# A change to a kernel

A Trainium2 kernel in Tile for eight cores. Each change is traced through the code before it is run; then its result is given, and at the end why.

## The kernel

This version passes the check below.

~~~python
import concourse.bass as bass
from concourse import mybir
from concourse.libnrt import (
    PhysicalAddress,
    get_dma_mask_from_physical,
    logical_to_physical_core_id,
)
from concourse.masks import make_identity
ALL8 = ("core_a", "core_b", "hbm")
BF = mybir.dt.bfloat16
F32 = mybir.dt.float32
ACT = mybir.ActivationFunctionType
ALU = mybir.AluOpType
AX = mybir.AxisListType
EPS = 1e-5
def input_shard_spec():
    return {"x": (ALL8, None, None), "ctx_1024": (ALL8, None, None)}
def gather_and_store(tc, out, mine, landing):
    nc = tc.nc
    with tc.collective(replica_groups=[list(range(8))], shared_outs=[landing[:]], sems=1) as cc:
        (recv,) = cc.sems
        for arm in tc.SwitchCoreId([mybir.EngineType.Pool]):
            rank = arm.logical % 8
            base = arm.logical - rank
            phys = [logical_to_physical_core_id(base + r, arm.node_id_4, trn_type="TRN2") for r in range(8)]
            root = phys[0]
            if rank == 0:
                total = 2 * sum(bin(get_dma_mask_from_physical(p, root)).count("1") for p in phys[1:])
                cc.wait_entry_barrier(synchronizes=[landing[:]])
                cc.wait_inc(recv, total, acquire=[landing[:]])
            else:
                pa = PhysicalAddress.from_phys(root, node_id=arm.node_id_4)
                for h in range(2):
                    cc.remote_dma(
                        landing[:, rank - 1, h * 128:(h + 1) * 128], mine[h * 64:(h + 1) * 64, :],
                        remote_sem=recv, pid=pa.pnc, routing_id=pa.rid,
                        dma_engine_mask=get_dma_mask_from_physical(arm.pa.phys, root),
                    )
        for h, eng in enumerate((nc.sync, nc.scalar)):
            eng.dma_start(out=out[0, :, :].rearrange("(i h) c -> h i c", h=2)[h], in_=mine[h * 64:(h + 1) * 64, :])
        nc.sync.dma_start(out=out[1:8, :, :].rearrange("r (i h) c -> i r (h c)", h=2), in_=landing[:])
def kernel(tc, ins, outs):
    nc = tc.nc
    with (
        tc.tile_pool(name="w", bufs=1) as W,
        tc.tile_pool(name="ps", bufs=1, space=bass.MemoryType.PSUM) as PS,
    ):
        E = mybir.EngineType
        with tc.manual_schedule(engines={E.PE, E.Activation, E.DVE, E.Pool, E.SP}):
            mine, landing = layers(tc, ins, W, PS)
        gather_and_store(tc, outs[0], mine, landing)
def layers(tc, ins, W, PS):
    nc = tc.nc
    V, S, PE, G = nc.vector, nc.scalar, nc.tensor, nc.gpsimd
    def w(shape, name, dt=BF):
        return W.tile(shape, dt, name=name, tag=name)
    def bank(i, name, shape=(128, 512), dt=F32):
        return PS.tile(list(shape), dt, name=name, tag=f"b{i}")
    col = lambda ap: ap.rearrange("(p o) -> p o", o=1)
    row = lambda ap: ap.rearrange("(o n) -> o n", o=1)
    xin = w([128, 128], "xin")
    x0 = w([128, 128], "x0", F32)
    order = w([128, 128], "order")
    ctx = w([120, 128], "ctx")
    wq = w([128, 1024], "wq")
    wkv = w([128, 2048], "wkv")
    wo = w([128, 8, 128], "wo")
    gw = w([128, 8], "gw")
    w1 = w([128, 8, 256], "w1")
    w2 = w([128, 8, 2, 128], "w2")
    aq = w([128, 128], "aq")
    ak = w([128, 128], "ak")
    av = w([128, 128], "av")
    wr1 = w([128, 128], "wr1")
    wr2 = w([128, 8], "wr2")
    ws1 = w([128, 512], "ws1")
    ws2 = w([128, 4, 128], "ws2")
    we1 = w([128, 8, 512], "we1")
    we2 = w([128, 8, 4, 128], "we2")
    cols = w([128, 4], "cols")
    br1 = w([128, 1], "br1")
    b1 = w([128, 256], "b1")
    be1 = w([128, 512], "be1")
    rows = w([1, 8 + 8 + 8 + 128 * 2], "rows")
    b2 = w([128, 128], "b2")
    be2 = w([128, 128], "be2")
    zero = w([128, 256], "zero")
    ones = w([128, 128], "ones")
    ident = w([128, 128], "ident")
    eps128 = w([128, 1], "eps128", F32)
    epst2 = w([128, 1], "epst2", F32)
    landing = w([64, 7, 256], "landing")
    vaug = w([120, 16, 65], "vaug")
    wfB = w([128, 128], "wfB")
    v1 = w([120, 129], "v1")
    nc.sync.dma_start(out=xin[:], in_=ins["x"][0])
    nc.scalar.dma_start(out=ctx[:], in_=ins["ctx_1024"][0])
    nc.gpsimd.dma_start(out=cols[:, 0:1], in_=col(ins["L0_xattn_ln_gamma"][:]))
    nc.gpsimd.dma_start(out=cols[:, 1:2], in_=col(ins["L0_xattn_ln_beta"][:]))
    V.memset(zero[:], 0.0)
    V.memset(ones[:], 1.0)
    V.memset(eps128[:], EPS * 128 * 128)
    V.memset(epst2[:], EPS * EPS)
    V.memset(vaug[:, :, 64:65], 1.0)
    V.memset(v1[:, 128:129], 1.0)
    V.memset(wr1[:], 0.0)
    V.memset(wr2[:], 0.0)
    V.memset(br1[:], 0.0)
    V.memset(br1[32:33, :], 1.0)
    V.memset(wfB[:], 0.0)
    wkv_in, wq_in = ins["L0_xattn_w_kv"], ins["L0_xattn_w_q"]
    nc.sync.dma_start(out=wkv[:, 0:512], in_=wkv_in[:, 0:512])
    nc.scalar.dma_start(out=wq[:, 0:512], in_=wq_in[:, 0:512])
    nc.sync.dma_start(out=wkv[:, 512:1024], in_=wkv_in[:, 512:1024])
    nc.sync.dma_start(out=wq[:, 512:1024], in_=wq_in[:, 512:1024])
    nc.sync.dma_start(out=wkv[:, 1024:2048], in_=wkv_in[:, 1024:2048])
    S.preload_act_table_set("natural_log_exp_and_others")
    make_identity(nc, ident[:])
    G.tensor_copy(order[:].rearrange("t (h i) -> t h i", h=2), ident[:].rearrange("t (i h) -> t h i", h=2))
    nc.gpsimd.dma_start(out=rows[:, 0:2], in_=row(ins["g_xattn"][:]))
    nc.gpsimd.dma_start(out=rows[:, 2:4], in_=row(ins["g_ffn"][:]))
    nc.gpsimd.dma_start(out=rows[:, 4:5], in_=row(ins["L0_xattn_gate"][:]))
    nc.gpsimd.dma_start(out=rows[:, 24:152], in_=row(ins["L0_xattn_b_out"][:]))
    G.memset(b1[:], 0.0)
    G.memset(b2[:], 0.0)
    nc.gpsimd.dma_start(out=b1[0:8, :], in_=ins["L0_ffn_b1"][:])
    nc.gpsimd.dma_start(out=gw[:], in_=ins["L0_ffn_gate_w"][:])
    nc.gpsimd.dma_start(out=rows[:, 8:16], in_=row(ins["L0_ffn_gate_b"][:]))
    nc.gpsimd.dma_start(out=cols[:, 3:4], in_=col(ins["L1_xattn_bk"][:]))
    nc.gpsimd.dma_start(out=b2[0:8, :], in_=ins["L0_ffn_b2"][:])
    nc.gpsimd.dma_start(out=cols[:, 2:3], in_=col(ins["L1_xattn_bq"][:]))
    nc.gpsimd.dma_start(out=rows[:, 152:280], in_=row(ins["L1_xattn_bv"][:]))
    G.memset(be1[:], 0.0)
    G.memset(be2[:], 0.0)
    nc.gpsimd.dma_start(out=be1[0:8, :], in_=ins["L1_ffn_be1"][:])
    nc.gpsimd.dma_start(out=be1[8:9, :], in_=row(ins["L1_ffn_bs1"][:]))
    nc.gpsimd.dma_start(out=wr1[:, 0:32], in_=ins["L1_ffn_Wr1"][:])
    nc.gpsimd.dma_start(out=wr2[0:32, :], in_=ins["L1_ffn_Wr2"][:])
    nc.gpsimd.dma_start(out=br1[0:32, :], in_=col(ins["L1_ffn_br1"][:]))
    nc.gpsimd.dma_start(out=wr2[32:33, :], in_=row(ins["L1_ffn_br2"][:]))
    nc.gpsimd.dma_start(out=be2[0:8, :], in_=ins["L1_ffn_be2"][:])
    nc.gpsimd.dma_start(out=be2[8:9, :], in_=row(ins["L1_ffn_bs2"][:]))
    G.memset(ws1[0:1, 0:1], 0.0)
    G.memset(landing[:], 0.0)
    nc.sync.dma_start(out=wo[:], in_=ins["L0_xattn_w_out"].rearrange("(t p) c -> p t c", p=128))
    nc.sync.dma_start(out=ak[:], in_=ins["L1_xattn_Wk"][:])
    nc.sync.dma_start(out=aq[:], in_=ins["L1_xattn_Wq"][:])
    nc.sync.dma_start(out=w1[:], in_=ins["L0_ffn_w1"].rearrange("e c h -> c e h"))
    nc.sync.dma_start(out=w2[:], in_=ins["L0_ffn_w2"].rearrange("e (p j) c -> p e (j c)", j=2))
    nc.sync.dma_start(out=av[:], in_=ins["L1_xattn_Wv"][:])
    nc.sync.dma_start(out=ws1[:], in_=ins["L1_ffn_Ws1"][:])
    nc.sync.dma_start(out=we1[:], in_=ins["L1_ffn_We1"].rearrange("e c h -> c e h"))
    nc.sync.dma_start(out=ws2[:], in_=ins["L1_ffn_Ws2"].rearrange("(p j) c -> p (j c)", j=4))
    nc.sync.dma_start(out=we2[:], in_=ins["L1_ffn_We2"].rearrange("e (p j) c -> p e (j c)", j=4))
    one1 = ones[0:1, :]
    dm = bank(7, "dm")
    def idle(n, cols_=256, t=dm):
        for _ in range(n):
            PE.matmul(t[:, 0:cols_], zero[:, 0:128], zero[:, 0:cols_], start=True, stop=True)
    def ln_stats(x, name):
        st = w([128, 6], name + "_st", F32)
        V.bn_stats(st[:], x)
        mv = w([128, 2], name + "_mv", F32)
        V.bn_aggr(mv[:], st[:])
        return mv
    def ln_apply(x, mv, rs, name, cols_=None):
        xn = w([128, 128], name + "_xn")
        V.tensor_scalar(xn[:], x, mv[:, 0:1], rs[:], ALU.subtract, ALU.mult)
        tp = bank(0, name + "_tp", (128, 128), BF)
        PE.transpose(tp[:], xn[:], (cols_ or ident)[:])
        return tp
    def ln_center(x, tot, name, b):
        sq = w([128, 128], name + "_sq")
        ss = w([128, 1], name + "_ss", F32)
        S.activation(sq[:], x[:], ACT.Square, accum_out=ss[:])
        nd = w([128, 1], name + "_nd", F32)
        V.scalar_tensor_tensor(nd[:], tot[:], tot[:], eps128[:], ALU.mult, ALU.subtract, reverse1=True)
        xc = w([128, 128], name + "_xc")
        V.tensor_scalar(xc[:], x[:], 128.0, tot[:], ALU.mult, ALU.subtract)
        tp = bank(b, name + "_tp", (128, 128), BF)
        PE.transpose(tp[:], xc[:], ident[:])
        xcT = w([128, 128], name + "_xcT")
        V.tensor_copy(xcT[:], tp[:])
        return xcT, ss, nd
    def ln_scale(xcT, ss, nd, name, b):
        lv = w([128, 1], name + "_lv", F32)
        S.activation(lv[:], ss[:], ACT.Ln, scale=128.0, bias=nd[:])
        rs = w([128, 1], name + "_rs")
        S.activation(rs[:], lv[:], ACT.Exp, scale=-0.5)
        R = bank(b, name + "_R", (128, 128))
        PE.matmul(R[:], rs[:].to_broadcast([128, 128]), ident[:], start=True, stop=True)
        xT = w([128, 128], name + "_xT")
        V.tensor_tensor(xT[:], xcT[:], R[:], ALU.mult)
        return xT
    idle(11)
    mv = ln_stats(xin[:], "ln0")
    ctp = bank(6, "ctp", (128, 120), BF)
    PE.transpose(ctp[:], ctx[:], ident[0:120, 0:120])
    ctxT = w([128, 120], "ctxT")
    V.tensor_copy(ctxT[:], ctp[:])
    lv = w([128, 1], "lv0", F32)
    S.activation(lv[:], mv[:, 1:2], ACT.Ln, scale=1.0 + EPS, bias=epst2[:])
    rs = w([128, 1], "rs0", F32)
    S.activation(rs[:], lv[:], ACT.Exp, scale=-0.5)
    xp = bank(5, "xp", (128, 128))
    PE.matmul(xp[:], order[:], xin[:], start=True, stop=True)
    sum0 = w([128, 1], "sum0", F32)
    S.activation(x0[:], xp[:], ACT.Copy, accum_out=sum0[:])
    idle(2)
    kT = w([128, 8, 120], "kT")
    qT = w([128, 8, 128], "qT")
    kps = [bank(1, "kp0"), bank(2, "kp1")]
    def k_mm(t):
        for j in range(4):
            p = 4 * t + j
            PE.matmul(kps[t][:, j * 120:(j + 1) * 120], wkv[:, p * 128:(p + 1) * 128], ctxT[:], start=True, stop=True)
    def k_copy(t):
        S.copy(kT[:, 4 * t:4 * t + 4, :], kps[t][:, 0:480].rearrange("p (j k) -> p j k", k=120))
    k_mm(0)
    tp = ln_apply(xin[:], mv, rs, "ln0", order)
    k_copy(0)
    k_mm(1)
    xT = w([128, 128], "xT0")
    V.tensor_scalar(xT[:], tp[:], cols[:, 0:1], cols[:, 1:2], ALU.mult, ALU.add)
    qps = []
    for i in range(4):
        qp = bank(3 + i, f"qp{i}")
        qps.append(qp)
        for j in range(2):
            p = 2 * i + j
            PE.matmul(qp[:, j * 128:(j + 1) * 128], wq[:, p * 128:(p + 1) * 128], xT[:], start=True, stop=True)
    def q_copy(i, copy):
        copy(qT[:, 2 * i:2 * i + 2, :], qps[i][:, 0:256].rearrange("p (j k) -> p j k", k=128))
    k_copy(1)
    q_copy(0, V.tensor_copy)
    q_copy(1, S.copy)
    q_copy(2, V.tensor_copy)
    nmean0 = w([128, 1], "nmean0", F32)
    V.tensor_scalar(nmean0[:], sum0[:], -1.0 / 128, None, ALU.mult)
    q_copy(3, S.copy)
    sps = {}
    nmax = w([128, 4, 4], "nmax")
    pT = w([120, 4, 512], "pT")
    half = [slice(0, 64), slice(64, 128)]
    def s_mm(t, b):
        for par in range(2):
            sps[2 * t + par] = bank(b[par], f"sp{2 * t + par}")
        for j in range(4):
            for par in range(2):
                r = half[par]
                PE.matmul(sps[2 * t + par][:, j * 120:(j + 1) * 120], qT[r, 4 * t + j, :], kT[r, 4 * t + j, :], start=True, stop=True)
    def s_max(g):
        V.tensor_reduce(nmax[:, g, :], sps[g][:, 0:480].rearrange("p (j k) -> p j k", k=120), AX.X, ALU.max, negate=True)
    vps = {}
    def v_mm(t, b):
        vps[t] = bank(b, f"vp{t}")
        PE.matmul(vps[t][0:120, :], ctxT[:], wkv[:, 1024 + 512 * t:1536 + 512 * t], start=True, stop=True)
    def v_copy(t):
        S.copy(vaug[:, 8 * t:8 * t + 8, 0:64], vps[t][0:120, :].rearrange("p (h d) -> p h d", d=64))
    sts = {}
    def st_mm(t, b):
        for par in range(2):
            sts[2 * t + par] = bank(b[par], f"st{2 * t + par}")
        for j in range(4):
            for par in range(2):
                r = half[par]
                PE.matmul(sts[2 * t + par][0:120, j * 128:(j + 1) * 128], kT[r, 4 * t + j, :], qT[r, 4 * t + j, :],
                          start=(j == 0), stop=False, skip_group_check=True)
    def inject(g, parts=1):
        for j in range(4):
            PE.matmul(sts[g][0:120, j * 128:(j + 1) * 128], nmax[:, g, j:j + 1].to_broadcast([128, 120]), ident[:],
                      start=False, stop=(j == 3), skip_group_check=True)
        n = 512 // parts
        for i in range(parts):
            S.activation(pT[:, g, i * n:(i + 1) * n], sts[g][0:120, i * n:(i + 1) * n], ACT.Exp, scale=0.125)
    ops = {}
    rds = {}
    oT = w([128, 8, 128], "oT")
    def e_of(p, par):
        g, j = 2 * (p // 4) + par, p % 4
        return pT[:, g, j * 128:(j + 1) * 128]
    oN = w([128, 8, 2, 64], "oN")
    heads = [[(p, 0) for p in range(4)], [(p, 1) for p in range(4)], [(4, 0), (4, 1), (5, 0), (5, 1)],
             [(6, 0), (6, 1), (7, 0), (7, 1)]]
    oNs = [oN[:, 0:4, 0, :], oN[:, 0:4, 1, :], oN[:, 4:6, :, :].rearrange("p a b d -> p (a b) d"),
           oN[:, 6:8, :, :].rearrange("p a b d -> p (a b) d")]
    def av_mm(g, b):
        ops[g] = bank(b, f"op{g}")
        for j, (p, par) in enumerate(heads[g]):
            PE.matmul(ops[g][:, j * 65:(j + 1) * 65], e_of(p, par), vaug[:, 2 * p + par, :], start=True, stop=True)
    def o_rec(g):
        rds[g] = w([128, 4], f"rd{g}", F32)
        V.reciprocal(rds[g][:], ops[g][:, 0:260].rearrange("p (j d) -> p j d", d=65)[:, :, 64])
    def o_mul(g):
        V.tensor_tensor(oNs[g], ops[g][:, 0:260].rearrange("p (j d) -> p j d", d=65)[:, :, 0:64],
                        rds[g][:].rearrange("p (j o) -> p j o", o=1).to_broadcast([128, 4, 64]), ALU.mult)
    def o_tr(p0, n, b, copy):
        otp = bank(b, f"otp{p0}", (128, n * 128), BF)
        for j in range(n):
            PE.transpose(otp[:, j * 128:(j + 1) * 128], oN[:, p0 + j, :, :].rearrange("p a d -> p (a d)"), ident[:])
        copy(oT[:, p0:p0 + n, :].rearrange("p a k -> p (a k)"), otp[:])
    def z_mm(p):
        PE.matmul(zp[:, 0:128], oT[:, p, :], wo[:, p, :], start=False, stop=(p == 7))
    v_mm(0, 7)
    v_copy(0)
    s_mm(0, (1, 0))
    s_max(0)
    v_mm(1, 3)
    v_copy(1)
    s_mm(1, (5, 2))
    s_max(1)
    st_mm(0, (6, 7))
    inject(0)
    s_max(2)
    inject(1)
    s_max(3)
    st_mm(1, (1, 0))
    inject(2)
    av_mm(0, 4)
    o_rec(0)
    o_mul(0)
    inject(3, 2)
    av_mm(1, 3)
    o_rec(1)
    o_mul(1)
    dmB = bank(6, "dmB")
    idle(2, 256, dmB)
    zp = bank(7, "zp")
    PE.matmul(zp[:, 128:133], one1, rows[:, 0:5], start=True, stop=True)
    ge = w([128, 5], "ge", F32)
    av_mm(2, 5)
    o_rec(2)
    S.activation(ge[:], zp[:, 128:133], ACT.Exp, scale=2.0)
    x0c = w([128, 128], "x0c", F32)
    S.activation(x0c[:], x0[:], ACT.Identity, bias=nmean0[:])
    av_mm(3, 2)
    o_mul(2)
    o_rec(3)
    V.tensor_scalar(ge[:], ge[:], 1.0, None, ALU.add)
    o_tr(0, 4, 1, S.copy)
    o_mul(3)
    PE.matmul(zp[:, 0:128], one1, rows[:, 24:152], start=True, stop=False)
    o_tr(4, 2, 0, S.copy)
    gr = w([128, 5], "gr", F32)
    V.reciprocal(gr[:], ge[:])
    idle(2, 256, dmB)
    o_tr(6, 1, 4, S.copy)
    o_tr(7, 1, 3, V.tensor_copy)
    for p in range(8):
        z_mm(p)
    gt = w([128, 5], "gt", F32)
    V.tensor_scalar(gt[:], gr[:], -2.0, 1.0, ALU.mult, ALU.add)
    g0 = w([128, 1], "g0", F32)
    V.tensor_tensor(g0[:], gt[:, 0:1], gt[:, 4:5], ALU.mult)
    hg = w([128, 1], "hg", F32)
    V.tensor_scalar(hg[:], gt[:, 3:4], 0.5, None, ALU.mult)
    x1 = w([128, 128], "x1", F32)
    sum1 = w([128, 1], "sum1", F32)
    V.scalar_tensor_tensor(x1[:], zp[:, 0:128], g0[:], x0c[:], ALU.mult, ALU.add, accum_out=sum1[:])
    c1 = bank(3, "c1")
    PE.matmul(c1[:, 0:120], ak[:], ctxT[:], start=True, stop=True)
    PE.matmul(c1[:, 128:256], aq[:], ident[:], start=True, stop=True)
    w1v = w1[:].rearrange("c e (p j) -> c e j p", j=2)
    b1v = b1[:].rearrange("e (p j) -> e j p", j=2)
    def pick(e):
        return ident[:, e:e + 1].to_broadcast([128, 128])
    hps = [bank((1, 2, 4, 5)[b], f"hp{b}") for b in range(4)]
    for b in range(4):
        for i in range(4):
            e, j = 2 * b + i // 2, i % 2
            PE.matmul(hps[b][:, i * 128:(i + 1) * 128], b1v[:, j, :], pick(e), start=(i == 0), stop=False, skip_group_check=True)
    cen1 = ln_center(x1, sum1, "ln1", 0)
    y0 = {}
    def f0_yb(t, es_):
        for i, e in enumerate(es_):
            y0[e] = t[:, i * 128:(i + 1) * 128]
            PE.matmul(y0[e], pick(e), b2[:], start=(i == 0), stop=False, skip_group_check=True)
    f0_yb(bank(7, "y01"), (0, 1))
    xT1 = ln_scale(*cen1, "ln1", 6)
    k1T = w([128, 120], "k1T")
    S.activation(k1T[:], c1[:, 0:120], ACT.Identity, bias=cols[:, 3:4])
    aqT = w([128, 128], "aqT")
    S.copy(aqT[:], c1[:, 128:256])
    lg = bank(0, "lg")
    PE.matmul(lg[:, 0:8], one1, rows[:, 8:16], start=True, stop=False)
    f0_yb(bank(3, "y23"), (2, 3))
    PE.matmul(lg[:, 0:8], xT1[:], gw[:], start=False, stop=True)
    h0 = w([128, 4, 512], "h0")
    nm = w([128, 1], "nm", F32)
    V.tensor_reduce(nm[:], lg[:, 0:8], AX.X, ALU.max, negate=True)
    m8 = w([128, 8], "m8", F32)
    V.max(m8[:], lg[:, 0:8])
    ee = w([128, 8], "ee", F32)
    es = w([128, 1], "es", F32)
    we = w([128, 8], "we", F32)
    def f0_main(b):
        for i in range(4):
            e, j = 2 * b + i // 2, i % 2
            PE.matmul(hps[b][:, i * 128:(i + 1) * 128], w1v[:, e, j, :], xT1[:], start=False, stop=(i == 3), skip_group_check=True)
    def f0_y(e):
        for j in range(2):
            k = 2 * (e % 2) + j
            PE.matmul(y0[e], h0[:, e // 2, k * 128:(k + 1) * 128], w2[:, e, j, :], start=False, stop=(j == 1), skip_group_check=True)
    def f0_step(acc, e):
        nxt = w([128, 128], f"acc{e}", F32)
        V.scalar_tensor_tensor(nxt[:], y0[e], we[:, e:e + 1], acc[:], ALU.mult, ALU.add)
        return nxt
    for b in range(4):
        f0_main(b)
    V.tensor_scalar(h0[:, 0, :], hps[0][:], 0.0, None, ALU.max)
    S.activation(ee[:], lg[:, 0:8], ACT.Exp, bias=nm[:], accum_out=es[:])
    S.activation(h0[:, 1, :], hps[1][:], ACT.Relu)
    rr = w([128, 1], "rr", F32)
    V.reciprocal(rr[:], es[:])
    V.scalar_tensor_tensor(we[:], lg[:, 0:8], m8[:, 1:2], ee[:], ALU.is_ge, ALU.mult)
    V.tensor_scalar(h0[:, 3, 256:512], hps[3][:, 256:512], 0.0, None, ALU.max)
    V.tensor_scalar(we[:], we[:], rr[:], gt[:, 2:3], ALU.mult, ALU.mult)
    S.activation(h0[:, 2, :], hps[2][:], ACT.Relu)
    S.activation(h0[:, 3, 0:256], hps[3][:, 0:256], ACT.Relu)
    ysc = w([128, 5, 128], "ysc")
    summed = {1: 0, 3: 1, 4: 2, 5: 3, 6: 4}
    def f0_dve(e):
        V.tensor_scalar(ysc[:, summed[e], :], y0[e], we[:, e:e + 1], None, ALU.mult)
    def f0_act(e):
        S.mul(ysc[:, summed[e], :], y0[e], we[:, e:e + 1])
    f0_yb(bank(6, "y45"), (4, 5))
    f0_y(0)
    f0_y(1)
    f0_y(2)
    f0_y(3)
    accA = f0_step(x1, 0)
    f0_dve(1)
    f0_act(3)
    accA = f0_step(accA, 2)
    f0_yb(bank(1, "y67"), (6, 7))
    f0_y(4)
    f0_y(5)
    f0_act(4)
    f0_act(5)
    f0_y(6)
    f0_y(7)
    f0_dve(6)
    accA = f0_step(accA, 7)
    c2 = bank(4, "c2")
    PE.matmul(c2[:, 0:120], aqT[:], k1T[:], start=True, stop=True)
    PE.matmul(c2[0:1, 128:248], cols[:, 2:3], k1T[:], start=True, stop=True)
    PE.matmul(c2[0:120, 256:384], ones[0:1, 0:120], rows[:, 152:280], start=True, stop=False)
    PE.matmul(c2[0:120, 256:384], ctxT[:], av[:], start=False, stop=True)
    zs = bank(2, "zs")
    for i in range(5):
        PE.matmul(zs[:, 0:128], ident[:], ysc[:, i, :], start=(i == 0), stop=(i == 4))
    x2 = w([128, 128], "x2", F32)
    sum2 = w([128, 1], "sum2", F32)
    V.scalar_tensor_tensor(x2[:], zs[:, 0:128], 1.0, accA[:], ALU.mult, ALU.add, accum_out=sum2[:])
    we1v = we1[:].rearrange("c e (p j) -> c e j p", j=4)
    ws1v = ws1[:].rearrange("c (p j) -> c j p", j=4)
    be1v = be1[:].rearrange("e (p j) -> e j p", j=4)
    hqs = {}
    def f1_bias(e, b):
        hqs[e] = bank(b, f"hq{e}")
        for j in range(4):
            PE.matmul(hqs[e][:, j * 128:(j + 1) * 128], be1v[:, j, :], pick(e), start=(j == 0), stop=False, skip_group_check=True)
    ws2g = w([128, 4, 128], "ws2g")
    G.tensor_scalar(ws2g[:], ws2[:], gt[:, 3:4], None, ALU.mult)
    s1 = bank(6, "s1")
    s1t = bank(0, "s1t")
    f1_bias(8, 5)
    cen2 = ln_center(x2, sum2, "ln2", 0)
    f1_bias(0, 1)
    xT2 = ln_scale(*cen2, "ln2", 7)
    gk = w([128, 120], "gk")
    S.copy(gk[:], c2[:, 0:120])
    bk = w([1, 120], "bk")
    S.copy(bk[:], c2[0:1, 128:248])
    S.mul(v1[:, 0:128], c2[0:120, 256:384], gt[0:120, 1:2])
    PE.matmul(s1[:, 0:120], one1, bk[:], start=True, stop=False)
    PE.matmul(s1t[0:120, 0:128], bk[:], one1, start=True, stop=False)
    PE.matmul(s1[:, 0:120], xT2[:], gk[:], start=False, stop=True)
    PE.matmul(s1t[0:120, 0:128], gk[:], xT2[:], start=False, stop=False)
    f1_bias(2, 2)
    f1_bias(3, 7)
    nm1 = w([128, 1], "nm1")
    V.tensor_reduce(nm1[:], s1[:, 0:120], AX.X, ALU.max, negate=True)
    PE.matmul(s1t[0:120, 0:128], nm1[:].to_broadcast([128, 120]), ident[:], start=False, stop=True)
    p1 = w([120, 128], "p1")
    S.activation(p1[:], s1t[0:120, 0:128], ACT.Exp, scale=float(128 ** -0.5))
    f1_bias(4, 6)
    o1 = bank(3, "o1")
    PE.matmul(o1[:, 0:129], p1[:], v1[:], start=True, stop=True)
    rd1 = w([128, 1], "rd1", F32)
    V.reciprocal(rd1[:], o1[:, 128:129])
    x3 = w([128, 128], "x3", F32)
    sum3 = w([128, 1], "sum3", F32)
    V.scalar_tensor_tensor(x3[:], o1[:, 0:128], rd1[:], x2[:], ALU.mult, ALU.add, accum_out=sum3[:])
    f1_bias(1, 4)
    idle(4, 256, bank(0, "dm3"))
    xT3 = ln_scale(*ln_center(x3, sum3, "ln3", 3), "ln3", 0)
    f1_bias(5, 3)
    h1 = w([128, 9, 512], "h1")
    def f1_main(e):
        for j in range(4):
            lw = we1v[:, e, j, :] if e < 8 else ws1v[:, j, :]
            PE.matmul(hqs[e][:, j * 128:(j + 1) * 128], lw, xT3[:], start=False, stop=(j == 3), skip_group_check=True)
    def silu(e):
        S.activation(h1[:, e, :], hqs[e][:], ACT.Silu)
    yq = {}
    def f1_y(e, t, i, start):
        yq[e] = t[:, i * 128:(i + 1) * 128]
        for j in range(4):
            rw = we2[:, e, j, :] if e < 8 else ws2g[:, j, :]
            PE.matmul(yq[e], h1[:, e, j * 128:(j + 1) * 128], rw, start=(start and j == 0), stop=(j == 3), skip_group_check=True)
    V.tensor_copy(wfB[:, 8:9], gt[:, 3:4])
    r1 = bank(0, "r1")
    PE.matmul(r1[:, 0:128], wr1[:], xT3[:], start=True, stop=True)
    f1_main(8)
    silu(8)
    r1s = w([128, 128], "r1s")
    V.tensor_scalar(r1s[:], r1[:, 0:128], br1[:], 0.0, ALU.add, ALU.max)
    f1_main(0)
    silu(0)
    l1 = bank(0, "l1")
    PE.matmul(l1[:, 0:8], r1s[:], wr2[:], start=True, stop=True)
    lr = l1[:, 0:8]
    n8 = w([128, 8], "n8", F32)
    V.max(n8[:], lr)
    d8 = w([128, 8], "d8", F32)
    V.tensor_scalar(d8[:], n8[:], n8[:, 0:1], None, ALU.subtract)
    f1_main(1)
    t8 = w([128, 8], "t8", F32)
    S.activation(t8[:], d8[:], ACT.Tanh, scale=0.5)
    silu(1)
    f1_main(2)
    silu(2)
    mh = w([128, 8], "mh", F32)
    V.tensor_scalar(mh[:], lr, n8[:, 1:2], hg[:], ALU.is_ge, ALU.mult)
    sg = w([128, 8], "sg", F32)
    V.tensor_scalar(sg[:], lr, n8[:, 0:1], 2.0, ALU.is_ge, ALU.mult)
    dn8 = w([128, 8], "dn8", F32)
    V.tensor_scalar(dn8[:], t8[:], -1.0, 1.0, ALU.mult, ALU.add)
    ms = w([128, 8], "ms", F32)
    V.scalar_tensor_tensor(ms[:], sg[:], -1.0, mh[:], ALU.add, ALU.mult)
    rd8 = w([128, 8], "rd8", F32)
    V.reciprocal(rd8[:], dn8[:])
    e8 = w([128, 8], "e8", F32)
    s8 = w([128, 1], "s8", F32)
    V.scalar_tensor_tensor(e8[:], t8[:], 1.0, rd8[:], ALU.add, ALU.mult, accum_out=s8[:])
    ed = w([128, 1], "ed", F32)
    V.tensor_scalar(ed[:], e8[:, 0:1], e8[:, 1:2], 0.25, ALU.subtract, ALU.mult)
    rs8 = w([128, 1], "rs8", F32)
    V.reciprocal(rs8[:], s8[:])
    f1_main(3)
    ya = bank(5, "ya")
    f1_y(8, ya, 0, True)
    f1_main(4)
    th = w([128, 1], "th", F32)
    S.activation(th[:], ed[:], ACT.Tanh, scale=rs8[:])
    silu(3)
    silu(4)
    f1_y(0, ya, 1, False)
    f1_bias(6, 1)
    f1_main(6)
    f1_main(5)
    silu(5)
    silu(6)
    wf = w([128, 8], "wf", F32)
    V.scalar_tensor_tensor(wf[:], ms[:], th[:], mh[:], ALU.mult, ALU.add)
    def step(acc, e, name):
        nxt = w([128, 128], name, F32)
        V.scalar_tensor_tensor(nxt[:], yq[e], wf[:, e:e + 1], acc[:], ALU.mult, ALU.add)
        return nxt
    acc = step(x3, 0, "accy0")
    V.tensor_copy(wfB[:, 0:8], wf[:])
    yb = bank(2, "yb")
    f1_y(1, yb, 0, True)
    f1_y(2, yb, 1, False)
    wfT = bank(0, "wfT", (128, 128), BF)
    PE.transpose(wfT[:], wfB[:], ident[:])
    ys = w([128, 2, 128], "ys")
    V.tensor_tensor(ys[:], yb[:, 0:256].rearrange("p (e c) -> p e c", e=2),
                    wf[:, 1:3].rearrange("p (e o) -> p e o", o=1).to_broadcast([128, 2, 128]), ALU.mult)
    wfTs = w([128, 128], "wfTs")
    V.tensor_copy(wfTs[:], wfT[:])
    f1_bias(7, 4)
    f1_main(7)
    silu(7)
    f1_y(3, bank(7, "y3"), 0, True)
    for i in range(2):
        PE.matmul(yq[8], ident[:], ys[:, i, :], start=False, stop=False, skip_group_check=True)
    PE.matmul(yq[8], wfTs[:], be2[:], start=False, stop=True, skip_group_check=True)
    f1_y(4, bank(6, "y4"), 0, True)
    f1_y(5, bank(3, "y5"), 0, True)
    acc = step(acc, 3, "accy3")
    acc8 = w([128, 128], "accy8", F32)
    V.tensor_scalar(acc8[:], yq[8], nmean0[:], None, ALU.subtract)
    acc = step(acc, 5, "accy5")
    acc8 = step(acc8, 4, "accy4")
    f1_y(6, bank(1, "y6x"), 0, True)
    acc = step(acc, 6, "accy6")
    tot = w([128, 128], "tot", F32)
    V.tensor_tensor(tot[:], acc[:], acc8[:], ALU.add)
    f1_y(7, bank(4, "y7x"), 0, True)
    mine = w([128, 128], "mine")
    V.scalar_tensor_tensor(mine[:], yq[7], wf[:, 7:8], tot[:], ALU.mult, ALU.add)
    return mine, landing
~~~

## The check

Each version is built for the chip and then run in the instruction-level simulator with its race detector on. The run must end, and the outputs must be finite and agree with the reference within bounds. A version can fail by a data race, a semaphore race, a deadlock, NaN or inf, wrong values, a read of memory that it has not written, or a refusal by the build. The simulator fills memory that was never written with NaN and refuses most reads of bytes that still belong to an earlier tile. Tile gives a tile its slot at its first write; tiles of one tag take their slots in the order in which the code first writes them, while other ready work may be reordered; a deadlock over slots is found when the kernel is built. The race detector takes semaphore waits and drains, with what follows from them, as order. Queue order serves between TensorE's matmuls and transposes, except in the row-tile case below; on another engine it does not order a compute instruction's write after an earlier compute instruction's read, whatever the distance. It also counts as data races, when nothing orders them, two engines on one PSUM bank and 32-partition quadrant, reads included; two matmuls from different row tiles of one tiling mode into one bank and quadrant; and two Pool instructions in which different Q7 cores both read or both write the same 16 partitions, the cores being counted from each operand's start partition. A wait on an engine's compute instruction covers its earlier compute instructions. Most reads of SBUF or PSUM bytes last written under another tensor's name are refused, padding included.

## Change 1, to the kernel above

~~~diff
--- before.py
+++ after.py
@@ -75,7 +75,10 @@
     wr2 = w([128, 8], "wr2")
     ws1 = w([128, 512], "ws1")
     ws2 = w([128, 4, 128], "ws2")
-    we1 = w([128, 8, 512], "we1")
+    we1 = w([128, 6, 512], "we1")
+    we1x = w([128, 2, 512], "we1x")
+    first = w([128, 2, 512], "first")
+    brow = w([1, 2, 512], "brow")
     we2 = w([128, 8, 4, 128], "we2")
     cols = w([128, 4], "cols")
     br1 = w([128, 1], "br1")
@@ -148,10 +151,15 @@
     nc.sync.dma_start(out=w1[:], in_=ins["L0_ffn_w1"].rearrange("e c h -> c e h"))
     nc.sync.dma_start(out=w2[:], in_=ins["L0_ffn_w2"].rearrange("e (p j) c -> p e (j c)", j=2))
     nc.sync.dma_start(out=av[:], in_=ins["L1_xattn_Wv"][:])
+    nc.sync.dma_start(out=we1x[:], in_=ins["L1_ffn_We1"][6:8, :, :].rearrange("e c h -> c e h"))
+    nc.sync.dma_start(out=first[:], in_=ins["L1_ffn_We1"][6:8, 0:1, :].rearrange("e o h -> o e h").to_broadcast([128, 2, 512]))
+    nc.sync.dma_start(out=brow[:], in_=ins["L1_ffn_be1"][6:8, :].rearrange("(o e) h -> o e h", o=1))
     nc.sync.dma_start(out=ws1[:], in_=ins["L1_ffn_Ws1"][:])
-    nc.sync.dma_start(out=we1[:], in_=ins["L1_ffn_We1"].rearrange("e c h -> c e h"))
+    nc.sync.dma_start(out=we1[:], in_=ins["L1_ffn_We1"][0:6, :, :].rearrange("e c h -> c e h"))
     nc.sync.dma_start(out=ws2[:], in_=ins["L1_ffn_Ws2"].rearrange("(p j) c -> p (j c)", j=4))
     nc.sync.dma_start(out=we2[:], in_=ins["L1_ffn_We2"].rearrange("e (p j) c -> p e (j c)", j=4))
+    G.tensor_tensor(we1x[:], we1x[:], first[:], ALU.subtract)
+    G.tensor_copy(we1x[0:1, :, :], brow[:])
     one1 = ones[0:1, :]
     dm = bank(7, "dm")
     def idle(n, cols_=256, t=dm):
@@ -453,6 +461,7 @@
     sum2 = w([128, 1], "sum2", F32)
     V.scalar_tensor_tensor(x2[:], zs[:, 0:128], 1.0, accA[:], ALU.mult, ALU.add, accum_out=sum2[:])
     we1v = we1[:].rearrange("c e (p j) -> c e j p", j=4)
+    we1xv = we1x[:].rearrange("c e (p j) -> c e j p", j=4)
     ws1v = ws1[:].rearrange("c (p j) -> c j p", j=4)
     be1v = be1[:].rearrange("e (p j) -> e j p", j=4)
     hqs = {}
@@ -496,11 +505,18 @@
     idle(4, 256, bank(0, "dm3"))
     xT3 = ln_scale(*ln_center(x3, sum3, "ln3", 3), "ln3", 0)
     f1_bias(5, 3)
+    xT3b = w([128, 128], "xT3b")
+    G.tensor_copy(xT3b[:], xT3[:])
+    G.memset(xT3b[0:1, :], 1.0)
     h1 = w([128, 9, 512], "h1")
     def f1_main(e):
         for j in range(4):
             lw = we1v[:, e, j, :] if e < 8 else ws1v[:, j, :]
             PE.matmul(hqs[e][:, j * 128:(j + 1) * 128], lw, xT3[:], start=False, stop=(j == 3), skip_group_check=True)
+    def f1_whole(e, b):
+        hqs[e] = bank(b, f"hq{e}")
+        for j in range(4):
+            PE.matmul(hqs[e][:, j * 128:(j + 1) * 128], we1xv[:, e - 6, j, :], xT3b[:], start=True, stop=True)
     def silu(e):
         S.activation(h1[:, e, :], hqs[e][:], ACT.Silu)
     yq = {}
@@ -557,8 +573,7 @@
     silu(3)
     silu(4)
     f1_y(0, ya, 1, False)
-    f1_bias(6, 1)
-    f1_main(6)
+    f1_whole(6, 1)
     f1_main(5)
     silu(5)
     silu(6)
@@ -573,6 +588,7 @@
     yb = bank(2, "yb")
     f1_y(1, yb, 0, True)
     f1_y(2, yb, 1, False)
+    f1_whole(7, 4)
     wfT = bank(0, "wfT", (128, 128), BF)
     PE.transpose(wfT[:], wfB[:], ident[:])
     ys = w([128, 2, 128], "ys")
@@ -580,8 +596,6 @@
                     wf[:, 1:3].rearrange("p (e o) -> p e o", o=1).to_broadcast([128, 2, 128]), ALU.mult)
     wfTs = w([128, 128], "wfTs")
     V.tensor_copy(wfTs[:], wfT[:])
-    f1_bias(7, 4)
-    f1_main(7)
     silu(7)
     f1_y(3, bank(7, "y3"), 0, True)
     for i in range(2):
~~~

### Trace

1. The diff, hunk by hunk.
 - Hunk 1: `we1` shrinks to `[128, 6, 512]`. New tiles are `we1x` and `first` `[128, 2, 512]` and `brow` `[1, 2, 512]`, each with its own tag in pool `w`.
 - Hunk 2: three new DMAs on `nc.sync`, the `we1` load cut to experts 0..5, and two Pool instructions that rewrite `we1x`.
 - Hunk 3: the view `we1xv`.
 - Hunk 4: new tile `xT3b`, written by a Pool copy and a Pool memset of row 0, and the function `f1_whole`.
 - Hunk 5: `f1_bias(6, 1)` and `f1_main(6)` become `f1_whole(6, 1)`, bank 1.
 - Hunk 6: `f1_whole(7, 4)` is placed before `wfT`, bank 4.
 - Hunk 7: `f1_bias(7, 4)` and `f1_main(7)` are removed.

2. Space and names. Per partition, `we1` loses 2048 bytes, `we1x` and `first` add 2048 each, `brow` reserves 2048 and `xT3b` 256, so growth is 4352 bytes. The largest tiles are 8 to 9 KiB (`we1`, `we2`, `h1`) and most others are 256 bytes to 4 KiB; the total is far below the 208 KiB or so that the Trainium skill's SBUF page leaves usable. No other `w(...)` call uses the names `we1x`, `first`, `brow` or `xT3b`.

3. Do the three loads have legal shapes?
 - `We1[6:8, :, :]` is `[2, 128, 512]` and becomes `[128, 2, 512]`, matching `we1x`.
 - `[6:8, 0:1, :]` is `[2, 1, 512]`; after `"e o h -> o e h"` it is `[1, 2, 512]`, and the broadcast gives step 0 with count 128 on dim 0. The destination names every element once, and only the source repeats; the DMA page of the Trainium skill allows a repeating source.
 - `be1[6:8, :]` with `o=1` gives `[1, 2, 512]`, which equals `brow`.
 - All go from DRAM to bf16 tiles on the same queue as the old `we1` load of the same tensor, so no cast is added. `be1` was already loaded into a bf16 tile by a 512-wide copy, and the old `f1_bias` used it without conversion. If `be1` were float32, the SP load into `brow` would be a cast; but the SP load of `We1` cannot cast, and the inputs go uniformly into bf16 tiles.
 - Descriptors: 128 partitions × 2 runs is small.

4. Are the Pool rewrites of `we1x` ordered? `G.tensor_tensor(we1x[:], we1x[:], first[:], ALU.subtract)` reads two DMA-written tiles in SBUF, starting at partition 0, with no PSUM operand. Tile records the read-after-write on both loads and makes Pool wait for them. Both DMAs precede it on SP and wait on nothing from Pool, so Pool cannot wait for ever here.
 Next comes `G.tensor_copy(we1x[0:1, :, :], brow[:])`. It writes partition 0, which the subtract both read and wrote. Could different cores collide? Both operands start at partition 0, so core 0 handles that row in both. The write after the earlier read on Pool is a tracked dependency through tile history, and Tile generates the semaphore for it. The new tile has no hand-written synchronisation that could hide it.

5. The arithmetic. Can a bias row replace weight row 0? Channels lie on the partitions of `xT3` (`ln_center` transposes tokens × channels). `xc` is `128*x - tot` with `tot` the fp32 row sum from `accum_out`, so the channel sum per token is 0 up to bf16 rounding, and the multiplication by `R` is one factor per token.
 Then Σ W[c]x[c] = Σ (W[c] − W[0])x[c]. Row c = 0 of the difference is 0, so channel 0 is free. The copy puts `be1[6]`, `be1[7]` there, and `xT3b[0, :] = 1.0` multiplies it. The matmul gives Wᵀx + b, which is what `f1_bias` + `f1_main` gave.
 Trips: e=6 uses slice 0, which is expert 6 in `we1x`, `first` and `brow`; e=7 uses slice 1. The `"c e (p j) -> c e j p"` view keeps the j split that `we2` expects, and both the bias and the weights are taken through it.

6. Is precision lost too far? The difference is rounded once to bf16, a relative error of at most 2^-8 per weight, of independent sign. The nonzero sum from rounding `xT3` is about √128 × 0.002, about 0.02, times one weight. That is comparable with the rounding error which bf16 `xT3` already brings to the dot product. Only experts 6 and 7 feel it; the router still reads `xT3` through `wr1`, so top-2 choices do not move. The bounds are not printed, so a small doubt stays.

7. `xT3b`. `G.tensor_copy(xT3b[:], xT3[:])` waits for the DVE multiply; `G.memset(xT3b[0:1, :], 1.0)` writes row 0 afterwards, start partition 0 in both, so again core 0. The PE reads `xT3b` in `f1_whole`, and a wait on the memset covers the earlier copy. Neither Pool instruction needs anything from later PE work. Pool's preceding instruction, `ws2g`, waits on `gt` and `ws2`, both finished without Pool's later work, so no cycle forms.

8. Bank 1. Writers of tag `b1` late on are `hq0`, `hq6`, `y6x`. `hqs[6]` gets its slot at the first `f1_whole` matmul, after `silu(0)`, the last reader of `hq0`. The four matmuls have `start=True` on columns 0..127, 128..255, 256..383 and 384..511. Does each start destroy its predecessor? It clears only has_written bits over the bank, not data, as the Trainium skill's PSUM page says, and nothing accumulates onto these columns later. `silu(6)` then reads all 512 columns, and `y6x` is written after it.

9. Bank 4. The order is `c2`, `hq1`, `hq7`, `y7x`. The new place for `hq7` is after `silu(1)` in ACT order, and `silu(1)` depends on `f1_main(1)`, earlier on the PE. `silu(7)` stays before `f1_y(7, ...)`, which reads `h1[:, 7, :]`. The move ahead of `wfT` places independent work first; `wfT` waits on `wfB`, not on bank 4. No new waiting ring appears.

10. Removed work and indices. `f1_main` is now called with 8, 0, 1, 2, 3, 4, 5. Does any call still reach index 6 or 7 of the six-expert `we1v`? None does. `f1_bias` runs for 8, 0, 2, 3, 4, 1, 5; rows 6 and 7 of `be1` simply go unread. `f1_y` still reads `we2`, which keeps eight experts.

11. Forecast. No certain fault was met. The riskiest new access is the Pool overwrite of `we1x[0:1]` just behind the in-place subtract. It is closed by the shared start partition 0 and Tile's tracked dependency, with the PE waiting on the later of the two. Next is the numerical identity, closed by the centring line in `ln_center`. The remaining doubt is the rounding bound and the partition-0 broadcast of a DRAM source. A pass is expected.

Verdict before the run: it passes the check (chance of passing: 87 in 100).

### Result

The version passed the check.

## Why change 1 passed

A near version read memory that it had not written, or went out of bounds:

~~~text
concourse.bass_interp.WorkerFailure: Worker process crashed during simulation: 1 (exit code 1), 2 (exit code 1), 3 (exit code 1), 4 (exit code 1), 5 (exit code 1), 6 (exit code 1), 7 (exit code 1), 8 (exit code 1)
Worker 1 raised RuntimeError: Attempt to read data for sbuf tensor we1x_120 (id: 24) accessed memory that's uninitialized
(The other workers' errors are in this exception's `raised`, and on stderr.)
~~~

From that version to this one:

~~~diff
--- before.py
+++ after.py
@@ -146,6 +146,4 @@
     G.memset(ws1[0:1, 0:1], 0.0)
     G.memset(landing[:], 0.0)
-    G.tensor_tensor(we1x[:], we1x[:], first[:], ALU.subtract)
-    G.tensor_copy(we1x[0:1, :, :], brow[:])
     nc.sync.dma_start(out=wo[:], in_=ins["L0_xattn_w_out"].rearrange("(t p) c -> p t c", p=128))
     nc.sync.dma_start(out=ak[:], in_=ins["L1_xattn_Wk"][:])
@@ -161,4 +159,6 @@
     nc.sync.dma_start(out=ws2[:], in_=ins["L1_ffn_Ws2"].rearrange("(p j) c -> p (j c)", j=4))
     nc.sync.dma_start(out=we2[:], in_=ins["L1_ffn_We2"].rearrange("e (p j) c -> p e (j c)", j=4))
+    G.tensor_tensor(we1x[:], we1x[:], first[:], ALU.subtract)
+    G.tensor_copy(we1x[0:1, :, :], brow[:])
     one1 = ones[0:1, :]
     dm = bank(7, "dm")
~~~

The change could most easily have broken at the rewrite of `we1x`, which must come after the load. The code closes this by position: `G.tensor_tensor(we1x[:], we1x[:], first[:], ALU.subtract)` is written after the `nc.sync.dma_start` lines that fill `we1x`, `first` and `brow`. Tile takes dependencies from the accesses in code order, so Pool gets a wait for those loads, and `G.tensor_copy(we1x[0:1, :, :], brow[:])` follows the subtract.

The near version differs only in having these two Pool lines before the SP loads. No write of `we1x` then precedes the subtract in the code, so no wait can be made, and the message names exactly that tensor: `we1x_120 (id: 24) accessed memory that's uninitialized`. The message does not name the instruction; the subtract is likely, as the only moved line that reads `we1x`. The loads written after it would also have replaced the rewritten weights (not run).

The algebra rests on `xc` being `128.0 * x - tot`, which makes the channel sum zero apart from rounding, so row 0 is free for the bias and `xT3b[0:1, :]` may be 1.0. The deciding rule comes from the code with Tile's code-order dependencies; the message shows its breach.

On a chip. No chip run of this version is shown, and a pass in the simulator leaves that open.

The trace in hindsight. Step 4 decided it: the loads are written ahead of the subtract, and Tile makes Pool wait.

Step 2, "The largest tiles are 8 to 9 KiB (`we1`, `we2`, `h1`)", is false for `we1`: 6 × 512 × 2 = 6144 bytes after the change. Its growth of 4352 bytes recounts correctly.

Step 10, "rows 6 and 7 of `be1` simply go unread", is false: `be1v[:, j, :]` feeds all 128 rows to every `f1_bias` matmul, and `pick(e)` weights rows 6 and 7 by zero.

Step 3, "on the same queue as the old `we1` load of the same tensor", is false of the tensor for `brow`: its source `be1` had been loaded only on `nc.gpsimd`, where a DMA may cast, so that load proves no dtype. Step 3 thus guessed the dtype of `be1`, and step 6 rested on unprinted bounds. The pass settles both for this check, with the broadcast load.

To carry over. When a change adds an in-place rewrite of a loaded tile, check that the rewrite is written after that tile's `dma_start`, because Tile orders accesses from the code and cannot wait for a load written later.
